# A change to a kernel

A Trainium2 kernel in raw Bass for eight cores. Each change is traced through the code before it is run; then its result is given, and at the end why.

## The inputs

From the reference program:

~~~python
kernel_name = 'mk_sandwich_d1_jaxref_1024_839b81'
~~~

The reference program's inputs, by name, type and shape, before any split over the cores:

~~~text
L0_attn_x: float32 [16, 2048, 1024]
L0_attn_z_q: float32 [1024, 1024]
L0_attn_b_q: float32 [1024]
L0_attn_z_k: float32 [1024, 1024]
L0_attn_b_k: float32 [1024]
L0_attn_w_v: float32 [1024, 1024]
L0_attn_b_v: float32 [1024]
L0_ffn_W_r: float32 [1024, 1024]
L0_ffn_W_k: float32 [1024, 1024]
L0_ffn_W_v: float32 [1024, 1024]
L0_ffn_mu_r: float32 [1024]
L0_ffn_mu_k: float32 [1024]
~~~

## The kernel

This version passes the check below. Parts that the changes do not touch are left out, as marked.

~~~python
import numpy as np
import concourse.bass as bass
import concourse.mybir as mybir
from concourse.bass_utils import run_bass_kernel_spmd
from contextlib import ExitStack
F32 = mybir.dt.float32
BF16 = mybir.dt.bfloat16
AF = mybir.ActivationFunctionType
ALU = mybir.AluOpType
D = 1024
SEQ = 2048
NSEQ = 2
NH = 16
NCH = 8
QB = 512
NQB = SEQ // QB
NKC = SEQ // 128
EPS = 1e-5
NPT = 6
HROW = 80
AHEAD = 1.6
SET_EXP_TANH = 0
SET_LN_EXP = 6
ENGINES = ("t", "v", "s", "g", "y")
class Prog:
    def __init__(self):
        self.ops = {e: [] for e in ENGINES}
        self.cnt = {}
        self.seen = {e: {} for e in ENGINES}
        self.now = 0.0
        self.busy = {e: 0.0 for e in ENGINES}
        self.eta = {}
    def emit(self, eng, fn, waits, sem, inc, d=0.1, lat=0.0):
        need = {}
        at = max(self.now, self.busy[eng])
        for tok in waits:
            if tok is None:
                continue
# ... lines 39 to 46 left out
        tok = None
# ... lines 48 to 53 left out
    def till(self, *toks):
        return max([0.0] + [self.eta.get(t, 0.0) + 0.05 - self.now
                            for t in toks if t is not None])
class Merge:
    def __init__(self, p):
        self.p = p
        self.live = []
        self.n = 0
    def add(self, gen, delay=0.0):
        self.n += 1
        self.live.append([self.p.now + delay, self.n, gen])
    def run(self, until):
        while not until():
            best = min(self.live, key=lambda x: (x[0], x[1]))
            self.p.now = max(self.p.now, best[0])
            try:
                dt = next(best[2])
                best[0] = self.p.now + max(dt, 0.0)
                self.n += 1
                best[1] = self.n
            except StopIteration:
                self.live.remove(best)
                if not self.live:
                    return
def build_nc():
# ... lines 79 to 81 left out
    x_in = nc.dram_tensor("x", [NSEQ, SEQ, D], F32, kind="ExternalInput").ap()
    w_in = {n: nc.dram_tensor(n, [D, D], F32, kind="ExternalInput").ap()
            for n in ["zq", "zk", "wvT", "wrT", "wkT", "wfT"]}
    pp_in = {n: nc.dram_tensor(n, [128, NCH], F32, kind="ExternalInput").ap()
             for n in ["bq", "bk", "mur", "muk"]}
    bv_in = nc.dram_tensor("bv", [128, D], F32, kind="ExternalInput").ap()
    ones_in = nc.dram_tensor("ones", [128, 128], F32,
                             kind="ExternalInput").ap()
    ident_in = nc.dram_tensor("ident", [128, 128], F32,
                              kind="ExternalInput").ap()
    out_d = nc.dram_tensor("out", [NSEQ, SEQ, D], F32,
                           kind="ExternalOutput").ap()
    s_q = [nc.dram_tensor("s_q%d" % s, [NCH, 128, SEQ], BF16,
                          kind="Internal").ap() for s in range(NSEQ)]
    s_k = [nc.dram_tensor("s_k%d" % s, [NCH, 128, SEQ], BF16,
                          kind="Internal").ap() for s in range(NSEQ)]
    s_v = [nc.dram_tensor("s_v%d" % s, [NCH, 128, NKC * 130], BF16,
                          kind="Internal").ap() for s in range(NSEQ)]
    s_att = [nc.dram_tensor("s_att%d" % s, [SEQ, D], BF16,
                            kind="Internal").ap() for s in range(NSEQ)]
    def sb(name, free, dtype, stack=es):
        return stack.enter_context(nc.sbuf_tensor(name, [128, free], dtype))
    w_sb = [sb("w%d" % i, NCH * D, BF16) for i in range(3)]
# ... lines 105 to 110 left out
    SM = {n: i for i, n in enumerate(
# ... lines 112 to 114 left out
    def smcol(name, i=None):
        j = SM[name]
        a = smc[:, j * NCH:(j + 1) * NCH]
        return a if i is None else a[:, i:i + 1]
    C_LNHALF, C_MHALF = 0, 4
    ksl = [sb("ksl%d" % i, SEQ, BF16) for i in range(2)]
    qsl = [sb("qsl%d" % i, QB, BF16) for i in range(2)]
    vsl = [sb("vsl%d" % i, NKC * 130 + 64, BF16) for i in range(2)]
    pt = [sb("pt%d" % i, 1024, BF16) for i in range(NPT)]
    af = [sb("af%d" % i, QB, BF16) for i in range(4)]
    attn_tm = sb("attn_tm", 4 * NH * HROW, BF16)
    rc = sb("rc", 4 * NH, F32)
    att_st = [sb("att_st%d" % i, D, BF16) for i in range(2)]
    psc = [es.enter_context(nc.psum_tensor("psc%d" % i, [128, 1024], F32))
           for i in range(2)]
    p_att = [es.enter_context(nc.psum_tensor("p_att%d" % i, [128, 512], F32))
             for i in range(2)]
    p_fil = [es.enter_context(nc.psum_tensor("p_fil%d" % i, [128, 512], F32))
# ... lines 133 to 136 left out
    bank_free = [None] * 8
    ring = {"n": 8, "at": 0}
    bank_busy = [False] * 8
    bank_at = [0] * 8
    def take_bank():
        idle = [i for i in range(ring["n"]) if not bank_busy[i]]
        if not idle:
            return None
        i = min(idle, key=lambda k: bank_at[k])
        bank_busy[i] = True
        return i
    def give_bank(i, tok):
        ring["at"] += 1
        bank_at[i] = ring["at"]
        bank_busy[i] = False
        bank_free[i] = tok
    sems = {}
    def T(fn, waits=(), inc=0, d=0.217):
        return p.emit("t", fn, waits, "t", inc, d)
    def V(fn, waits=(), d=0.7):
        return p.emit("v", fn, waits, "v", 1, d)
    def S(fn, waits=(), d=0.65):
        return p.emit("s", fn, waits, "s", 1, d)
    def G(fn, waits=(), d=0.7):
        return p.emit("g", fn, waits, "g", 1, d)
    def dma(queue, fn, sem, waits=(), lat=3.0, d=None):
        return p.emit(queue, fn, waits, "d_" + sem, 16,
                      d or (0.5 if queue == "y" else 0.9), lat)
    alone = {"act": True}
    def on_act(ds, dv):
        return alone["act"] and p.busy["s"] + ds < p.busy["v"] + dv
    def pe_ready(ahead=0.25):
        return p.busy["t"] - p.now - ahead
    act_set = {"now": None}
    def need_set(k):
        if act_set["now"] != k:
            act_set["now"] = k
            p.emit("s", lambda s, k=k: s.add_instruction(
                mybir.InstLoadActFuncSet(
                    name=nc.get_next_instruction_name(), act_func_set_id=k,
                    ins=[], outs=[])), (), None, 0)
    def load_w(slot, name, waits=()):
        return dma("g", lambda g: g.dma_start(
            out=w_sb[slot][:].rearrange("p (c d) -> p c d", c=NCH),
            in_=w_in[name].rearrange("(c p) d -> p c d", p=128)),
            "w%d" % slot, waits, 30.0)
    def wchunk(slot, ci, lo, hi):
        return w_sb[slot][:, ci * D + lo:ci * D + hi]
    need_set(SET_LN_EXP)
    tk_c = [dma("g", lambda g: g.dma_start(out=ident_bf[:], in_=ident_in),
                "c0"),
            dma("g", lambda g: g.dma_start(out=ones_bf[:], in_=ones_in),
                "c1")]
    W = {}
    for n in ["bq", "bk", "mur", "muk"]:
        tk_c.append(dma("y", lambda y, n=n: y.dma_start(
            out=smcol(n), in_=pp_in[n]), "c_" + n))
    tk_bv = dma("g", lambda g: g.dma_start(out=bv_row[:], in_=bv_in), "c2")
    tk_cst = V(lambda v: v.memset(cst[:, C_LNHALF:C_LNHALF + 1],
                                  float(np.log(0.5))))
    tk_cst = V(lambda v: v.memset(cst[:, C_MHALF:C_MHALF + 4], -0.5))
    tk_cst = V(lambda v: v.memset(ones_row[:], 1.0 / 128))
    for i in range(2):
        tk_vpad = V(lambda v, i=i: v.memset(
            vsl[i][:, NKC * 130:NKC * 130 + 64], 0.0))
    for i in range(4):
        tk_afpad = V(lambda v, i=i: v.memset(af[i][64:96, :], 0.0))
    es_a = ExitStack()
    xa = [sb("xa%d" % i, D, F32, es_a) for i in range(3)]
    xn_tm = [sb("xn_tm%d" % i, D, BF16, es_a) for i in range(2)]
    xn_fm = [sb("xn_fm%d" % i, NCH * QB, BF16, es_a) for i in range(4)]
# ... lines 208 to 211 left out
    lamb = [sb("lamb%d" % i, QB, F32, es_a) for i in range(4)]
    w8 = [sb("w8_%d" % i, NCH * QB, BF16, es_a) for i in range(3)]
    bh = [sb("bh%d" % i, NCH * QB // 2, BF16, es_a) for i in range(4)]
    a_sc = sb("a_sc", QB, F32, es_a)
    a_scb = [sb("a_scb%d" % i, QB, BF16, es_a) for i in range(2)]
    v_st = [sb("v_st%d" % i, NH * 65, BF16, es_a) for i in range(3)]
    for i in range(3):
        tk_vone = V(lambda v, i=i: v.memset(
            v_st[i][:].rearrange("p (h x) -> p h x", x=65)[:, :, 64:65],
            1.0))
    def first_weights():
        yield p.till(lnA["xtok"][2])
        for slot, n in enumerate(["zk", "wvT", "zq"]):
            W[n] = load_w(slot, n, [lnA["xtok"][2] if n == "zk" else None])
            yield p.till(W[n]) - 1.0
    def norm_setup(which):
        slot, b, zn = (0, "bk", "znk") if which == "k" else (2, "bq", "znq")
        cq, sq, tz, ns = (("cqk", "sqk", "tzk", "nsk") if which == "k"
                          else ("cqq", "sqq", "tzq", "nsq"))
        while ("zk" if which == "k" else "zq") not in W:
            yield 0.3
        wz = W["zk" if which == "k" else "zq"]
        yield p.till(wz)
        bi = take_bank()
        while bi is None:
            yield 0.2
            bi = take_bank()
        tok = A["w8_free"][2]
        for h in range(2):
            t0 = V(lambda v, h=h: v.tensor_mul(
                w8[2][:], w_sb[slot][:, h * 4 * D:(h + 1) * 4 * D],
                w_sb[slot][:, h * 4 * D:(h + 1) * 4 * D]), [wz, tok], 2.3)
            yield p.till(t0)
            for dc in range(NCH):
                for ci in range(4):
                    tok = T(lambda t, dc=dc, ci=ci, h=h: t.matmul(
                        banks[bi][:, h * NCH + dc:h * NCH + dc + 1],
                        w8[2][:, ci * D + dc * 128:ci * D + (dc + 1) * 128],
                        ones_bf[:, 0:1], start=(ci == 0), stop=(ci == 3),
                        skip_group_check=True), [t0, tk_c[1], bank_free[bi]],
                        1 if (ci == 3 and dc == NCH - 1) else 0, 0.06)
            yield p.till(tok)
        A["w8_free"][2] = tok
        tk0 = V(lambda v: v.tensor_copy(smcol("tmp1"),
                                        banks[bi][:, NCH:2 * NCH]),
                [tok, A.get("tmp")], 0.2)
        tk1 = V(lambda v: v.scalar_tensor_tensor(
            smcol(zn), banks[bi][:, 0:NCH], 1e-30, smcol("tmp1"),
            ALU.max, ALU.add), [tk0], 0.2)
        give_bank(bi, tk1)
        tk2 = S(lambda s: s.activation(smcol(zn), smcol(zn), AF.Ln), [tk1],
                0.2)
        tk3 = S(lambda s: s.activation(smcol(zn), smcol(zn), AF.Exp,
                                       scale=0.5), [tk2], 0.2)
        e0 = S(lambda s: s.activation(smcol("tmp0"), smcol(b), AF.Exp,
                                      scale=2.0), tk_c + [A.get("tmp")], 0.2)
        e1 = S(lambda s: s.activation(smcol("tmp1"), smcol(b), AF.Exp,
                                      scale=-2.0), tk_c + [tk1], 0.2)
        yield p.till(e1)
        tk4 = V(lambda v: v.tensor_scalar(smcol(zn), smcol(zn), 1e-15, None,
                                          ALU.max), [tk3], 0.2)
        V(lambda v: v.tensor_scalar(smcol(tz), smcol(zn), 2.0, None,
                                    ALU.mult), [tk4], 0.2)
        V(lambda v: v.tensor_scalar(smcol("m" + tz), smcol(zn), -2.0, None,
# ... lines 276 to 280 left out
        d2 = V(lambda v: v.tensor_add(smcol("tmp0"), smcol("tmp0"),
                                      smcol("tmp1")), [d0], 0.2)
        d3 = V(lambda v: v.tensor_scalar(smcol("tmp0"), smcol("tmp0"), 0.5,
                                         None, ALU.mult), [d2], 0.2)
        d4 = V(lambda v: v.reciprocal(smcol("tmp1"), smcol(zn)), [tk4, d2],
               0.2)
        d5 = V(lambda v: v.tensor_mul(smcol(cq), smcol("tmp0"),
                                      smcol("tmp1")), [d3, d4], 0.2)
        d6 = V(lambda v: v.reciprocal(smcol("tmp1"), smcol("tmp0")),
               [d3, d5], 0.2)
        d7 = V(lambda v: v.tensor_mul(smcol("tmp1"), smcol("tmp1"),
                                      smcol(zn)), [d6], 0.2)
        d8 = V(lambda v: v.scalar_tensor_tensor(
            smcol(ns), smcol("tmp1"), -1.0, smcol(sq), ALU.mult, ALU.mult),
            [d7, d1], 0.2)
        A["tmp"] = d8
        A["norm_" + which] = d8
    A = {"xn": {}, "xnf_free": [None] * 4, "lam": {}, "lam_free":
         [None] * 4, "w8_free": [None] * 3, "w8_i": 0, "w8_busy":
         [False] * 3, "tail": [], "v_free": [None] * 3, "bh_free":
         [None] * 4, "xa_free": [None] * 3, "xtm_free": [None, None],
         "st_i": 0, "kst": {}, "vst": {}, "qst": {}, "done": {},
         "sc_free": None, "sc_busy": False, "ev": {}, "v_busy": [False] * 3, "scb_free": [None, None], "dg_free": None,
         "a_mv_free": [None, None], "proj_done": {}, "used": {}, "tails": 0,
         "bh_busy": {0: False, 2: False}}
    lnA = {"xtok": {}}
    def load_xa(s, b, tt):
        n = (s * NQB + b) * 4 + tt
        i = n % 3
        lnA["xtok"][n] = dma("y", lambda y: y.dma_start(
            out=xa[i][:], in_=x_in[s, b * QB + tt * 128:
                                   b * QB + (tt + 1) * 128, :]),
            "xa%d" % i, [A["xa_free"][i]], 6.0)
    def a_ln(s, b, gap):
        par = b % 2
        mv, sm = a_mv[par], a_sm[par]
        base = (s * NQB + b) * 4
        tk_mv = []
        mvt = mv[:].rearrange("p (t k) -> p t k", k=2)
        for tt in range(4):
            n = base + tt
            if n not in lnA["xtok"]:
                load_xa(s, b, tt)
            yield p.till(lnA["xtok"][n])
            st = a_st[tt]
            tk = []
            for h in range(2):
                tk.append(V(lambda v, h=h, st=st, i=n % 3: v.bn_stats(
                    st[:, h * 6:(h + 1) * 6],
                    xa[i][:, h * 512:(h + 1) * 512]),
                    [lnA["xtok"][n]], 0.68))
                yield gap
            tk_mv.append(V(lambda v, st=st, tt=tt: v.bn_aggr(
                mv[:, tt * 2:tt * 2 + 2],
                st[:].rearrange("p (k x) -> p k x", x=6)),
                tk + [A["a_mv_free"][par]], 0.2))
            ve = V(lambda v, tt=tt: v.tensor_scalar(
                sm[:, tt:tt + 1], mv[:, tt * 2 + 1:tt * 2 + 2], EPS, None,
# ... lines 339 to 348 left out
            tk_n = V(lambda v, i=n % 3, j=j, tt=tt: v.tensor_scalar(
                xn_tm[j][:], xa[i][:], sm[:, 4 + tt:5 + tt],
                sm[:, 8 + tt:9 + tt], ALU.mult, ALU.add),
                [nm, A["xtm_free"][j]], 0.82)
            A["xa_free"][n % 3] = tk_n
            yield gap
            A["xtm_free"][j] = dma("y", lambda y, j=j, tt=tt:
                                   y.dma_start_transpose(
                xn_fm[b][:].rearrange("p (c t) -> p c t", c=NCH)
                [:, :, tt * 128:(tt + 1) * 128], xn_tm[j][:]),
                "xp%d" % j, [tk_n, A["xnf_free"][b]], 3.0, 1.3)
            A["xn"].setdefault((s, b), []).append(A["xtm_free"][j])
            n2 = n + 3
            if n2 < (s + 1) * NQB * 4:
                load_xa(s, (n2 // 4) % NQB, n2 % 4)
        r4 = sm[:, 4:8]
        u = sm[:, 12:16]
# ... lines 366 to 371 left out
        A["a_mv_free"][par] = l4
        yield p.till(A["dg_free"])
        ld = None
        for tt in range(4):
            ld = V(lambda v, tt=tt: v.tensor_scalar(
# ... lines 377 to 392 left out
        A["lam"][(s, b)] = tl
    def group(lhs, rhs, waits, late, extra=None):
        bi = take_bank()
        while bi is None:
            yield 0.1
            bi = take_bank()
        tok = None
        yield p.till(*waits, bank_free[bi])
        if extra:
            T(lambda t, bi=bi: t.matmul(
                banks[bi], extra[0], extra[1], start=True, stop=False,
                skip_group_check=True),
                list(waits) + [extra[2], tk_cst, bank_free[bi]])
        for ci in range(NCH):
            while p.busy["t"] > p.now + (AHEAD if late() else 0.25):
                yield pe_ready(AHEAD if late() else 0.25)
            tok = T(lambda t, ci=ci, bi=bi: t.matmul(
                banks[bi], lhs(ci), rhs(ci),
                start=(ci == 0 and not extra),
                stop=(ci == NCH - 1), skip_group_check=True),
                list(waits) + [bank_free[bi]], 1 if ci == NCH - 1 else 0)
            fill["n"] += 1
            yield 0.0
# ... lines 416 to 419 left out
        slot = 0 if which == "k" else 2
        cq, sq, ns = (("cqk", "sqk", "nsk") if which == "k"
                      else ("cqq", "sqq", "nsq"))
        wt = W["zk" if which == "k" else "zq"]
# ... lines 424 to 433 left out
        for dc in range(NCH):
# ... lines 435 to 442 left out
    def ball_evict(un, dc, bi, tok, cq, sq, ns):
# ... lines 444 to 451 left out
        if on_act(0.63, 0.41):
            un["tok"][dc] = S(lambda s_: s_.activation(
                w8[wi][:, dc * QB:(dc + 1) * QB],
                w8[wi][:, dc * QB:(dc + 1) * QB], AF.Identity,
                scale=smcol(cq, dc), bias=smcol(sq, dc)), [tu], 0.63)
        else:
            un["tok"][dc] = V(lambda v: v.tensor_scalar(
                w8[wi][:, dc * QB:(dc + 1) * QB],
                w8[wi][:, dc * QB:(dc + 1) * QB],
                smcol(cq, dc), smcol(sq, dc), ALU.mult, ALU.add),
                [tu], 0.41)
        A["ev"][(s, b)] = A["ev"].get((s, b), 0) + 1
        if A["ev"][(s, b)] == 2 * NCH:
            A["lam_free"][b] = tu
    def a_proj_v(s, b, late):
        xf = xn_fm[b][:].rearrange("p (c t) -> p c t", c=NCH)
        for tt in range(4):
            j = (b * 4 + tt) % 3
            tk = []
            while A["v_busy"][j]:
                yield 0.2
            A["v_busy"][j] = True
            for hf in range(2):
                for dt in group(
                        lambda ci, tt=tt: xf[:, ci:ci + 1, tt * 128:
                                             (tt + 1) * 128].squeeze(1),
                        lambda ci, hf=hf: wchunk(1, ci, hf * 512,
                                                 (hf + 1) * 512),
                        A["xn"][(s, b)] + [W["wvT"]], late,
                        (ones_row[:], bv_row[:, hf * 512:(hf + 1) * 512],
                         tk_bv) if s == 0 else None):
                    yield dt
                bi, tok = group_out.pop()
                M.add(v_evict(s, b * 4 + tt, j, hf, bi, tok, tk))
    def v_evict(s, kc, j, hf, bi, tok, tk):
        vv = v_st[j][:].rearrange("p (h x) -> p h x", x=65)
        yield p.till(tok)
        dst = vv[:, hf * 8:(hf + 1) * 8, 0:64]
        src = banks[bi].rearrange("p (h x) -> p h x", x=64)
        if s == 0 and on_act(0.6, 0.69):
            te = S(lambda s_: s_.activation(dst, src, AF.Identity),
                   [tok, A["v_free"][j], tk_vone], 0.6)
        elif s == 0:
            te = V(lambda v: v.tensor_copy(dst, src),
                   [tok, A["v_free"][j], tk_vone], 0.69)
        else:
            te = V(lambda v: v.tensor_tensor(
                dst, src, bv_row[:, hf * 512:(hf + 1) * 512].rearrange(
                    "p (h x) -> p h x", x=64), ALU.add),
                [tok, tk_bv, A["v_free"][j], tk_vone], 0.69)
        give_bank(bi, te)
        tk.append(te)
        if len(tk) < 2:
            return
        A["v_free"][j] = dma("g", lambda g: g.dma_start(
            out=s_v[s][:, :, kc * 130:(kc + 1) * 130].rearrange(
                "a p x -> p a x"),
            in_=v_st[j][:].rearrange("p (a x) -> p a x", x=130)),
            "vst%d" % j, tk, 8.0)
        A["vst"][(s, j)] = A["v_free"][j]
        A["v_n"] = A.get("v_n", 0) + 1
        A["v_busy"][j] = False
    def a_proj(units, late, gap):
        for which, s, b in units:
            while len(A["xn"].get((s, b), ())) < 4 or (
                    which != "v" and (s, b) not in A["lam"]):
                yield gap
            while {"k": "zk", "v": "wvT", "q": "zq"}[which] not in W:
                yield 0.3
            if which == "v":
                gen = a_proj_v(s, b, late)
            else:
                gen = a_proj_ball(s, b, which, late)
            for dt in gen:
                yield dt
            A["used"].setdefault((s, b), set()).add(which)
            if len(A["used"][(s, b)]) == 3:
                A["xnf_free"][b] = ("t", p.cnt["t"])
                A["proj_done"][(s, b)] = True
            if s == 1 and b == NQB - 1:
                slot = {"k": 0, "v": 1, "q": 2}[which]
                n = ["wkT", "wrT", "wfT"][slot]
                W[n] = load_w(slot, n, [("t", p.cnt["t"])])
    def a_lns(s, gap):
        for b in range(NQB):
            while s > 0 and ((s - 1, b) not in A["proj_done"] or
                             A["ev"][(s - 1, b)] < 2 * NCH):
                yield 0.5
            for d in a_ln(s, b, gap):
                yield d
    tail_at = [0.0]
    def act_slot(ahead, every):
        while p.now < tail_at[0] or p.busy["s"] > p.now + ahead[0]:
            yield max(tail_at[0] - p.now, p.busy["s"] - p.now - ahead[0],
                      0.05)
        tail_at[0] = p.now + every[0]
    def a_tail_half(un, h, ahead, every):
        which, wi = un["which"], un["wi"]
        wt = w8[wi]
        tz = "tzk" if which == "k" else "tzq"
        HB = NCH * QB // 2
        hb = bh[un["bh"] + h]
        a = wt[:, h * HB:(h + 1) * HB]
        while any(h * 4 + k not in un["tok"] for k in range(4)):
            yield 0.5
        tin = [un["tok"][h * 4 + k] for k in range(4)]
# ... lines 558 to 606 left out
    def a_tail(un, ahead, every):
        s, b, which, wi = un["s"], un["b"], un["which"], un["wi"]
        wt = w8[wi]
# ... lines 610 to 618 left out
        tok = None
        for dc in range(NCH):
# ... lines 621 to 632 left out
        yield p.till(tok)
        while A["sc_busy"]:
            yield 0.2
        A["sc_busy"] = True
        sc, scb = a_sc, a_scb[wi % 2]
        q1 = S(lambda s_, bi=bi: s_.activation(
            sc[:], banks[bi], AF.Ln, scale=0.25, bias=1.0),
            [tok, A["sc_free"]])
        give_bank(bi, q1)
        yield p.till(q1)
# ... lines 643 to 648 left out
        q4 = S(lambda s_: s_.activation(
            scb[:], sc[:], AF.Exp, scale=-1.0,
            bias=cst[:, C_LNHALF:C_LNHALF + 1]),
            [q3, tk_cst, A["scb_free"][wi % 2]])
        A["sc_free"] = q4
        yield p.till(q4)
        w3 = wt[:].rearrange("p (c t) -> p c t", c=NCH)
        fin = V(lambda v: v.tensor_tensor(
            w3, w3, scb[:].unsqueeze(1).broadcast_to([128, NCH, QB]),
            ALU.mult), [q4], 2.3)
        A["scb_free"][wi % 2] = fin
        A["sc_busy"] = False
        dst = s_k[s] if which == "k" else s_q[s]
        A["w8_free"][wi] = dma("g", lambda g: g.dma_start(
            out=dst[:, :, b * QB:(b + 1) * QB].rearrange("c p t -> p c t"),
            in_=w3), "w8_%d" % wi, [fin], 7.0)
        A[which + "st"][(s, b)] = A["w8_free"][wi]
        A["w8_busy"][wi] = False
        A["bh_busy"][un["bh"]] = False
        A["done"][(s, b, which)] = True
    def a_tails(n, ahead, every):
        while n:
            base = 2 * (A["tails"] % 2)
            if not A["tail"] or A["bh_busy"][base]:
                yield 0.5
                continue
            un = A["tail"].pop(0)
            un["bh"], un["tw"] = base, []
            A["bh_busy"][base] = True
            A["tails"] += 1
            n -= 1
            M.add(a_tail_half(un, 0, ahead, every))
            M.add(a_tail_half(un, 1, ahead, every))
            M.add(a_tail(un, ahead, every))
            yield 0.5
    B = {"exp": {}, "pv": {}, "pvg": {}, "g": 0, "qk": {}, "evac": {}, "ld": {},
         "tr": {}, "attn_free": None, "att_store": {}, "blk": {},
         "ast_free": [None, None], "af_free": [None] * 4, "pairs": 0}
    def pair_of(i):
        return i // 32, (i // 8) % 4, i % 8
    def emit_loads(i):
        s, qb, pr = pair_of(i)
        sl = i % 2
        vw = [A["vst"][(s, j)] for j in range(3)]
        if i == 0:
            tk = [first_keys(b) for b in range(NQB - 1)]
        else:
            kw = [A["kst"][(s, b)] for b in range(NQB)]
            tk = [dma("y", lambda y: y.dma_start(
                out=ksl[sl][:], in_=s_k[s][pr, :, :]), "ksl%d" % sl,
                kw + [B["qk"].get(i - 2)])] * NQB
        tq = dma("y", lambda y: y.dma_start(
            out=qsl[sl][:], in_=s_q[s][pr, :, qb * QB:(qb + 1) * QB]),
            "qsl%d" % sl, [A["qst"][(s, qb)], B["qk"].get(i - 2)])
        tv = dma("y", lambda y: y.dma_start(
            out=vsl[sl][:, 0:NKC * 130], in_=s_v[s][pr, :, :]),
            "vsl%d" % sl, vw + [B["pv"].get(i - 2), tk_vpad])
        B["ld"][i] = (tk, tq, tv)
    def first_keys(b):
        return dma("y", lambda y: y.dma_start(
            out=ksl[0][:, b * QB:(b + 1) * QB],
            in_=s_k[0][0, :, b * QB:(b + 1) * QB]), "kfirst%d" % b,
            [A["kst"][(0, b)]])
    def ready(i):
        s, qb, pr = pair_of(i)
        return ((s, qb, "q") in A["done"] and (
            i == 0 or all((s, b, "k") in A["done"] for b in range(NQB))))
    def emit_qk(g):
        i, c = divmod(g, 16)
        sl = i % 2
        reg = psc[g % 2]
        tk, tq, _ = B["ld"][i]
        wt = [tk[c // 4], tq, B["exp"].get(g - 2)]
        if g < 2:
            wt += [bank_free[2 + 2 * (g % 2)], bank_free[3 + 2 * (g % 2)]]
        T(lambda t: t.matmul(
            reg[:, 0:512], ksl[sl][0:64, c * 128:(c + 1) * 128],
            qsl[sl][0:64, :], start=True, stop=True,
            skip_group_check=True), wt, 0, 0.2)
        tok = T(lambda t: t.matmul(
            reg[:, 512:1024], ksl[sl][64:128, c * 128:(c + 1) * 128],
            qsl[sl][64:128, :], start=True, stop=True,
            skip_group_check=True), (), 1, 0.21)
        B["qkg"] = tok
        B["q"][g] = tok
        if c == 15:
            B["qk"][i] = tok
    B["q"] = {}
    def emit_exp(g):
        B["exp"][g] = S(lambda s: s.activation(
            pt[g % NPT][:], psc[g % 2][:], AF.Exp, scale=0.125),
            [B["q"][g], B["pvg"].get(g - NPT)], 1.03)
    def emit_pv(g):
        i, c = divmod(g, 16)
        sl = i % 2
        wt = [B["exp"][g], B["ld"][i][2]]
        if c == 0:
            wt += B["evac"].get(i - 1, [bank_free[6], bank_free[7]])
        po = pt[g % NPT]
        T(lambda t: t.matmul(
            p_att[0][:, :], vsl[sl][:, c * 130:c * 130 + 128],
            po[:, 0:512], start=(c == 0), stop=(c == 15),
            skip_group_check=True), wt)
        tok = T(lambda t: t.matmul(
            p_att[1][:, :], vsl[sl][:, c * 130 + 65:c * 130 + 193],
            po[:, 512:1024], start=(c == 0), stop=(c == 15),
            skip_group_check=True), (), 1)
        B["pvg"][g] = tok
        if c == 15:
            B["pv"][i] = tok
    PVPOS = [3 + 0.8 * c for c in range(16)]
    def attention():
        emit_loads(0)
        emit_qk(0)
        emit_qk(1)
        for i in range(64):
            s, qb, pr = pair_of(i)
            done = 0
            for c in range(16):
                g = i * 16 + c
                B["g"] = g
                emit_exp(g)
                if c == 2 and i + 1 < 64:
                    while not ready(i + 1):
                        yield 0.2
                    emit_loads(i + 1)
                if i == 0 and c == 9:
                    while (0, 3, "k") not in A["done"]:
                        yield 0.2
                    B["ld"][0][0].append(first_keys(3))
                while c >= 3 and i and i - 1 not in B["evac"]:
                    yield 0.1
                while done < 16 and PVPOS[done] <= c + 1e-6:
                    emit_pv(i * 16 + done)
                    done += 1
                yield p.till(B["exp"][g]) - 0.2
                if g + 2 < 64 * 16:
                    emit_qk(g + 2)
                yield 0.0
            M.add(pair_out(i))
            B["pairs"] = i + 1
    def pair_out(i):
        s, qb, pr = pair_of(i)
        yield p.till(B["pv"][i])
        ev = []
        tt3 = attn_tm[:].rearrange("p (t h x) -> p t h x", t=4, h=NH)
        for h in range(2):
            k = (i % 2) * 2 + h
            a = af[k]
            ev.append(V(lambda v, h=h, a=a: v.tensor_copy(
                a[0:65, :], p_att[h][0:65, :]),
                [B["pv"][i], B["af_free"][k], tk_afpad], 0.68))
        B["evac"][i] = ev
        while pr == 0 and qb + s > 0 and ((s, qb - 1) if qb else
                                          (s - 1, NQB - 1)) \
                not in B["att_store"]:
            yield 0.2
        for h in range(2):
            k = (i % 2) * 2 + h
            head = pr * 2 + h
            B["af_free"][k] = dma(
                "y", lambda y, a=af[k], head=head: y.dma_start_transpose(
                    tt3[:, :, head:head + 1, :].squeeze(2), a[0:HROW, :]),
                "af%d" % k,
                [ev[h], B["attn_free"] if pr == 0 else None], 2.5, 1.2)
        if pr == 7:
            B["blk"][(s, qb)] = list(B["af_free"])
            M.add(b_norm(s, qb))
    def b_norm(s, qb):
        yield p.till(*B["blk"][(s, qb)])
        tt3 = attn_tm[:].rearrange("p (t h x) -> p t h x", t=4, h=NH)
        t1 = V(lambda v: v.reciprocal(
            rc[:].rearrange("p (t h) -> p t h", t=4),
            tt3[:, :, :, 64:65].squeeze(3)),
            B["blk"][(s, qb)] + [B["attn_free"]], 0.56)
        for tt in range(4):
            j = tt % 2
# ... lines 826 to 831 left out
            B["attn_free"] = tn
            B["ast_free"][j] = dma("g", lambda g, tt=tt, j=j: g.dma_start(
                out=s_att[s][qb * QB + tt * 128:qb * QB + (tt + 1) * 128,
                             :], in_=att_st[j][:]), "ast%d" % j, [tn], 4.0)
            yield p.till(B["ast_free"][1 - j])
        B["att_store"][(s, qb)] = list(B["ast_free"])
    C = {}
    def c_alloc():
# ... lines 840 to 866 left out
        c["c1"] = {}
    def rstd(dst, ve, mv, eps, waits):
        t1 = V(lambda v: v.tensor_scalar(
            ve, mv[:].rearrange("p (t k) -> p t k", k=2)[:, :, 1:2]
            .squeeze(2), eps, None, ALU.add), waits, 0.17)
        return G(lambda g: g.tensor_tensor(
            dst, ve, cst[:, C_MHALF:C_MHALF + 4], ALU.pow), [t1])
    def stats(src, st, mv, tt, waits):
        tk = []
        for h in range(2):
            tk.append(V(lambda v, h=h: v.bn_stats(
                st[:, h * 6:(h + 1) * 6], src[:, h * 512:(h + 1) * 512]),
                waits, 0.69))
        return V(lambda v: v.bn_aggr(
            mv[:, tt * 2:tt * 2 + 2],
            st[:].rearrange("p (k x) -> p k x", x=6)), tk, 0.21)
    def c_first(n, s, b):
        while (s, b) not in B["att_store"]:
            yield 0.5
        x1 = [C["x1"][(n % 3) * 4 + tt] for tt in range(4)]
        ld = []
# ... lines 888 to 899 left out
        tk = []
# ... lines 901 to 910 left out
        tk = []
# ... lines 912 to 953 left out
        C["c1"][n] = tx
    def mixed(dst, mu, n, waits):
        xf = C["xf"][:].rearrange("p (c t) -> p c t", c=NCH)
        cur = xf[:, :, 16:528]
        td = None
        for h in range(2):
            hs = slice(h * 4, h * 4 + 4)
            td = V(lambda v, hs=hs: v.tensor_sub(
                dst[:, hs, :], xf[:, hs, 15:527], cur[:, hs, :]),
                C["c1"][n] + [C["halo"]] + waits, 1.22)
            yield p.till(td)
        te = None
        for ci in range(NCH):
# ... lines 967 to 1018 left out
    def gate(bi, tok, j, hf, got):
        yield p.till(tok)
        while C["t_busy"][j][hf]:
            yield 0.2
        C["t_busy"][j][hf] = True
        need_set(SET_EXP_TANH)
        got["t"] = S(lambda s: s.activation(
            C["t"][j][:, hf * 512:(hf + 1) * 512], banks[bi], AF.Tanh,
            scale=0.5), [tok, C["t_free"][j][hf]], 0.6)
        give_bank(bi, got["t"])
# ... lines 1029 to 1045 left out
    def c_second(n, s, b, late):
        while n not in C["mixk"]:
# ... lines 1048 to 1052 left out
        for dc in range(NCH):
# ... lines 1054 to 1062 left out
        while n not in C["mixr"]:
            yield 0.2
        tk4 = []
        for tt in range(4):
# ... lines 1067 to 1070 left out
            for hf in range(2):
# ... lines 1072 to 1094 left out
                M.add(gated(bi, tok, tt, j, hf, got, tg, tk4,
                            lambda t4, tt: c_last(n, s, b, t4, tt)))
    def c_last(n, s, b, tk, tt):
        sm = C["sm"][n % 3]
        k = (n % 3) * 4 + tt
# ... lines 1100 to 1103 left out
        nm, c2 = sm[:, 28 + tt:29 + tt], sm[:, 20 + tt:21 + tt]
        t0 = V(lambda v: v.tensor_scalar(ve, mv[:, 1:2], 4 * EPS, None,
                                         ALU.add), [tk], 0.16)
        r4 = G(lambda g: g.tensor_tensor(
            rs, ve, cst[:, C_MHALF:C_MHALF + 1], ALU.pow), [t0])
        yield p.till(r4)
        t1 = V(lambda v: v.scalar_tensor_tensor(
# ... lines 1111 to 1113 left out
        if on_act(1.06, 0.75):
            t3 = S(lambda s_: s_.activation(x1[:], x1[:], AF.Identity,
                                            bias=nm), [t2], 1.06)
        else:
            t3 = V(lambda v: v.tensor_scalar(x1[:], x1[:], nm, None,
                                             ALU.add), [t2], 0.75)
# ... lines 1120 to 1122 left out
        C["g_free"][tt] = t4
        C["x1_free"][k] = dma("g", lambda g: g.dma_start(
            out=out_d[s, r0:r0 + 128, :], in_=x1[:]), "out%d" % k, [t4], 4.0)
        C["out_n"] = C.get("out_n", 0) + 1
        if C["out_n"] % 4 == 0:
            C["fin_%d" % n] = True
    order_c = [(s, b) for s in range(NSEQ) for b in range(NQB)]
    def c_firsts():
        for n, (s, b) in enumerate(order_c):
            while n >= 3 and "fin_%d" % (n - 3) not in C:
                yield 0.5
            for dt in c_first(n, s, b):
                yield dt
    def c_seconds(late):
        for n, (s, b) in enumerate(order_c):
            for dt in c_second(n, s, b, late):
                yield dt
    M = Merge(p)
    for src, dst in [("mur", "murm1"), ("muk", "mukm1")]:
        V(lambda v, src=src, dst=dst: v.tensor_scalar(
            smcol(dst), smcol(src), -1.0, 1.0, ALU.mult, ALU.add), tk_c, 0.2)
    ahead, every = [3.0], [0.0]
    for tt in range(3):
        load_xa(0, 0, tt)
    M.add(first_weights())
    M.add(norm_setup("k"))
    M.add(a_lns(0, 0.2))
    M.add(a_proj([("k", 0, 0), ("v", 0, 0), ("k", 0, 1), ("v", 0, 1),
                  ("q", 0, 0), ("k", 0, 2), ("v", 0, 2), ("v", 0, 3),
                  ("k", 0, 3)], lambda: True, 0.5))
    M.add(norm_setup("q"))
    M.add(a_tails(5, ahead, every))
    M.run(lambda: len(A["done"]) >= 4 and "k" in A["used"].get((0, 3), ())
          and A["v_n"] == 16 and not any(bank_busy[2:]))
    ring["n"] = 2
    alone["act"] = False
    ahead[0], every[0] = 0.7, 4.4
    fill["n"] = 0
    M.add(attention())
    M.add(a_lns(1, 0.5))
    units = [("q", 0, b) for b in range(1, NQB)]
    for b in range(NQB):
        units += [("k", 1, b), ("v", 1, b), ("q", 1, b)]
    M.add(a_proj(units, lambda: fill["n"] < 960 * B["g"] / 400, 0.5))
    M.add(a_tails(11, ahead, every))
    M.run(lambda: len(A["done"]) == 16)
    now = list(p.cnt.items())
    for e in ("v", "y", "g"):
        p.emit(e, None, now, None, 0)
    es_a.close()
    c_alloc()
    g0 = B["g"]
    fill["n"] = 0
    M.add(c_firsts())
    M.add(c_mixes())
    M.add(c_seconds(lambda: B["pairs"] == 64 or fill["n"] < 1200 *
                    (B["g"] - g0) / (1023 - g0)))
    M.run(lambda: 63 in B["evac"])
    ring["n"] = 8
    alone["act"] = True
    for i in range(2):
        bank_free[2 + i] = bank_free[4 + i] = B["exp"][1023]
        bank_free[6 + i] = B["evac"][63][i]
    M.run(lambda: False)
    out_toks = [(n, v) for n, v in p.cnt.items() if n.startswith("d_out")]
    p.emit("g", None, out_toks, None, 0)
    p.emit("g", None, [(n, v) for n, v in p.cnt.items()
                       if n.startswith("d_")], None, 0)
    for n in p.cnt:
        sems[n] = es.enter_context(nc.semaphore("sem_" + n))
    with nc.Block() as block, \
            nc.allow_low_precision(
                reason="bf16 intermediates; validated vs tolerance"):
        def replay(name, eng):
            for ws, fn, sem, inc in p.ops[name]:
                ws = list(ws)
                if fn is None:
                    for n, val in ws:
                        eng.wait_ge(sems[n], val)
                    continue
                for n, val in ws[:-1]:
                    eng.wait_ge(sems[n], val)
                if ws and name == "t":
                    eng.wait_ge(sems[ws[-1][0]], ws[-1][1])
                    ws = []
# ... lines 1208 to 1215 left out
        def _(t):
            replay("t", t)
        @block.vector
        def _(v):
            replay("v", v)
        @block.scalar
        def _(s):
            replay("s", s)
        @block.sync
        def _(y):
            replay("y", y)
        @block.gpsimd
        def _(g):
            replay("g", g)
# ... lines 1230 to 1234 left out
    def pp(v):
        return np.ascontiguousarray(
            np.asarray(v, f32).reshape(NCH, 128).T)
# ... lines 1238 to 1255 left out
    for core in range(8):
# ... lines 1257 to 1263 left out
~~~

## The check

Each version is built for the chip and then run in the instruction-level simulator with its race detector on. The run must end, and the outputs must be finite and agree with the reference within bounds. A version can fail by a data race, a semaphore race, a deadlock, NaN or inf, wrong values, a read of memory that it has not written, or a refusal by the build. The simulator fills memory that was never written with NaN and refuses most reads of bytes that still belong to an earlier tile.

## Change 1, to the kernel above

~~~diff
--- before.py
+++ after.py
@@ -179,7 +179,7 @@
         return dma("g", lambda g: g.dma_start(
             out=w_sb[slot][:].rearrange("p (c d) -> p c d", c=NCH),
             in_=w_in[name].rearrange("(c p) d -> p c d", p=128)),
-            "w%d" % slot, waits, 30.0)
+            "w%d" % slot, waits, 33.0)
     def wchunk(slot, ci, lo, hi):
         return w_sb[slot][:, ci * D + lo:ci * D + hi]
     need_set(SET_LN_EXP)
@@ -236,22 +236,24 @@
         while bi is None:
             yield 0.2
             bi = take_bank()
-        tok = A["w8_free"][2]
+        tok = A["pt_free"]
         for h in range(2):
-            t0 = V(lambda v, h=h: v.tensor_mul(
-                w8[2][:], w_sb[slot][:, h * 4 * D:(h + 1) * 4 * D],
-                w_sb[slot][:, h * 4 * D:(h + 1) * 4 * D]), [wz, tok], 2.3)
+            t0 = None
+            for ci in range(4):
+                wc = w_sb[slot][:, (h * 4 + ci) * D:(h * 4 + ci + 1) * D]
+                t0 = V(lambda v, wc=wc, ci=ci: v.tensor_mul(
+                    pt[ci][:], wc, wc), [wz, tok], 0.62)
             yield p.till(t0)
             for dc in range(NCH):
                 for ci in range(4):
                     tok = T(lambda t, dc=dc, ci=ci, h=h: t.matmul(
                         banks[bi][:, h * NCH + dc:h * NCH + dc + 1],
-                        w8[2][:, ci * D + dc * 128:ci * D + (dc + 1) * 128],
+                        pt[ci][:, dc * 128:(dc + 1) * 128],
                         ones_bf[:, 0:1], start=(ci == 0), stop=(ci == 3),
                         skip_group_check=True), [t0, tk_c[1], bank_free[bi]],
                         1 if (ci == 3 and dc == NCH - 1) else 0, 0.06)
             yield p.till(tok)
-        A["w8_free"][2] = tok
+        A["pt_free"] = tok
         tk0 = V(lambda v: v.tensor_copy(smcol("tmp1"),
                                         banks[bi][:, NCH:2 * NCH]),
                 [tok, A.get("tmp")], 0.2)
@@ -299,18 +301,20 @@
          [None] * 4, "w8_free": [None] * 3, "w8_i": 0, "w8_busy":
          [False] * 3, "tail": [], "v_free": [None] * 3, "bh_free":
          [None] * 4, "xa_free": [None] * 3, "xtm_free": [None, None],
-         "st_i": 0, "kst": {}, "vst": {}, "qst": {}, "done": {},
-         "sc_free": None, "sc_busy": False, "ev": {}, "v_busy": [False] * 3, "scb_free": [None, None], "dg_free": None,
+         "st_i": 0, "kst": {}, "vst": {}, "vblk": {}, "qst": {}, "done": {},
+         "sc_free": None, "sc_busy": False, "pt_free": None, "ev": {}, "v_busy": [False] * 3, "scb_free": [None, None], "dg_free": None,
          "a_mv_free": [None, None], "proj_done": {}, "used": {}, "tails": 0,
          "bh_busy": {0: False, 2: False}}
-    lnA = {"xtok": {}}
+    lnA = {"xtok": {}, "at": 0.0}
     def load_xa(s, b, tt):
         n = (s * NQB + b) * 4 + tt
         i = n % 3
+        at = max(p.now, lnA["at"], p.till(A["xa_free"][i]) + p.now)
+        lnA["at"] = at + (6.0 if p.now < 110 else 3.0)
         lnA["xtok"][n] = dma("y", lambda y: y.dma_start(
             out=xa[i][:], in_=x_in[s, b * QB + tt * 128:
                                    b * QB + (tt + 1) * 128, :]),
-            "xa%d" % i, [A["xa_free"][i]], 6.0)
+            "xa%d" % i, [A["xa_free"][i]], lnA["at"] - p.now + 1.0)
     def a_ln(s, b, gap):
         par = b % 2
         mv, sm = a_mv[par], a_sm[par]
@@ -508,9 +512,10 @@
                 "a p x -> p a x"),
             in_=v_st[j][:].rearrange("p (a x) -> p a x", x=130)),
             "vst%d" % j, tk, 8.0)
-        A["vst"][(s, j)] = A["v_free"][j]
-        A["v_n"] = A.get("v_n", 0) + 1
         A["v_busy"][j] = False
+        if kc % 4 == 3:
+            A["vblk"][(s, kc // 4)] = list(A["v_free"])
+            A["vst"][s] = list(A["v_free"])
     def a_proj(units, late, gap):
         for which, s, b in units:
             while len(A["xn"].get((s, b), ())) < 4 or (
@@ -689,30 +694,39 @@
     def emit_loads(i):
         s, qb, pr = pair_of(i)
         sl = i % 2
-        vw = [A["vst"][(s, j)] for j in range(3)]
-        if i == 0:
-            tk = [first_keys(b) for b in range(NQB - 1)]
-        else:
-            kw = [A["kst"][(s, b)] for b in range(NQB)]
-            tk = [dma("y", lambda y: y.dma_start(
-                out=ksl[sl][:], in_=s_k[s][pr, :, :]), "ksl%d" % sl,
-                kw + [B["qk"].get(i - 2)])] * NQB
         tq = dma("y", lambda y: y.dma_start(
             out=qsl[sl][:], in_=s_q[s][pr, :, qb * QB:(qb + 1) * QB]),
             "qsl%d" % sl, [A["qst"][(s, qb)], B["qk"].get(i - 2)])
+        if i == 0:
+            B["ld"][i] = ({}, tq, {})
+            return
+        kw = [A["kst"][(s, b)] for b in range(NQB)]
+        tk = dma("y", lambda y: y.dma_start(
+            out=ksl[sl][:], in_=s_k[s][pr, :, :]), "ksl%d" % sl,
+            kw + [B["qk"].get(i - 2)])
         tv = dma("y", lambda y: y.dma_start(
             out=vsl[sl][:, 0:NKC * 130], in_=s_v[s][pr, :, :]),
-            "vsl%d" % sl, vw + [B["pv"].get(i - 2), tk_vpad])
-        B["ld"][i] = (tk, tq, tv)
-    def first_keys(b):
-        return dma("y", lambda y: y.dma_start(
-            out=ksl[0][:, b * QB:(b + 1) * QB],
-            in_=s_k[0][0, :, b * QB:(b + 1) * QB]), "kfirst%d" % b,
-            [A["kst"][(0, b)]])
+            "vsl%d" % sl, A["vst"][s] + [B["pv"].get(i - 2), tk_vpad])
+        B["ld"][i] = (dict.fromkeys(range(NQB), tk), tq,
+                      dict.fromkeys(range(NQB), tv))
+    def first_pair():
+        for b in range(NQB):
+            while (0, b, "k") not in A["done"]:
+                yield 0.2
+            B["ld"][0][0][b] = dma("y", lambda y, b=b: y.dma_start(
+                out=ksl[0][:, b * QB:(b + 1) * QB],
+                in_=s_k[0][0, :, b * QB:(b + 1) * QB]), "kfirst%d" % b,
+                [A["kst"][(0, b)]])
+            while (0, b) not in A["vblk"]:
+                yield 0.2
+            B["ld"][0][2][b] = dma("y", lambda y, b=b: y.dma_start(
+                out=vsl[0][:, b * 520:(b + 1) * 520],
+                in_=s_v[0][0, :, b * 520:(b + 1) * 520]), "vfirst%d" % b,
+                A["vblk"][(0, b)] + [tk_vpad])
     def ready(i):
         s, qb, pr = pair_of(i)
-        return ((s, qb, "q") in A["done"] and (
-            i == 0 or all((s, b, "k") in A["done"] for b in range(NQB))))
+        return ((s, qb, "q") in A["done"] and (s, NQB - 1) in A["vblk"] and
+                all((s, b, "k") in A["done"] for b in range(NQB)))
     def emit_qk(g):
         i, c = divmod(g, 16)
         sl = i % 2
@@ -737,11 +751,11 @@
     def emit_exp(g):
         B["exp"][g] = S(lambda s: s.activation(
             pt[g % NPT][:], psc[g % 2][:], AF.Exp, scale=0.125),
-            [B["q"][g], B["pvg"].get(g - NPT)], 1.03)
+            [B["q"][g], B["pvg"].get(g - NPT, A["pt_free"])], 1.03)
     def emit_pv(g):
         i, c = divmod(g, 16)
         sl = i % 2
-        wt = [B["exp"][g], B["ld"][i][2]]
+        wt = [B["exp"][g], B["ld"][i][2][min(c + 1, 15) // 4]]
         if c == 0:
             wt += B["evac"].get(i - 1, [bank_free[6], bank_free[7]])
         po = pt[g % NPT]
@@ -759,6 +773,9 @@
     PVPOS = [3 + 0.8 * c for c in range(16)]
     def attention():
         emit_loads(0)
+        M.add(first_pair())
+        while 0 not in B["ld"][0][0]:
+            yield 0.2
         emit_qk(0)
         emit_qk(1)
         for i in range(64):
@@ -772,10 +789,10 @@
                     while not ready(i + 1):
                         yield 0.2
                     emit_loads(i + 1)
-                if i == 0 and c == 9:
-                    while (0, 3, "k") not in A["done"]:
-                        yield 0.2
-                    B["ld"][0][0].append(first_keys(3))
+                while i == 0 and min(c + 2, 15) // 4 not in B["ld"][0][0]:
+                    yield 0.2
+                while i == 0 and min(c + 1, 15) // 4 not in B["ld"][0][2]:
+                    yield 0.2
                 while c >= 3 and i and i - 1 not in B["evac"]:
                     yield 0.1
                 while done < 16 and PVPOS[done] <= c + 1e-6:
@@ -1147,14 +1164,15 @@
     M.add(first_weights())
     M.add(norm_setup("k"))
     M.add(a_lns(0, 0.2))
-    M.add(a_proj([("k", 0, 0), ("v", 0, 0), ("k", 0, 1), ("v", 0, 1),
-                  ("q", 0, 0), ("k", 0, 2), ("v", 0, 2), ("v", 0, 3),
-                  ("k", 0, 3)], lambda: True, 0.5))
+    M.add(a_proj([("k", 0, 0), ("k", 0, 1), ("v", 0, 0), ("v", 0, 1),
+                  ("k", 0, 2), ("q", 0, 0), ("k", 0, 3), ("v", 0, 2),
+                  ("v", 0, 3)], lambda: True, 0.5))
     M.add(norm_setup("q"))
     M.add(a_tails(5, ahead, every))
-    M.run(lambda: len(A["done"]) >= 4 and "k" in A["used"].get((0, 3), ())
-          and A["v_n"] == 16 and not any(bank_busy[2:]))
+    M.run(lambda: (0, 2, "k") in A["done"] and (0, 0, "q") in A["done"]
+          and "k" in A["used"].get((0, 3), ()))
     ring["n"] = 2
+    M.run(lambda: not any(bank_busy[2:]))
     alone["act"] = False
     ahead[0], every[0] = 0.7, 4.4
     fill["n"] = 0
~~~

### Trace

1. The diff, hunk by hunk.
- `load_w`: latency estimate 30 to 33, model only.
- `norm_setup`: scratch moves from `w8[2]` to `pt[0..3]`; one 4096-wide multiply becomes four 1024-wide ones; `A["pt_free"]` replaces `A["w8_free"][2]`.
- `A`: adds `vblk` and `pt_free`. `load_xa`: a new estimate only.
- `v_evict`: drops `v_n`, records `vblk` and `vst[s]` when `kc % 4 == 3`.
- `emit_loads`: pair 0 loads only `qsl`; `first_pair` loads `ksl[0]` and `vsl[0]` in four blocks, with semaphores `kfirst0..3` and `vfirst0..3`.
- `ready`: also asks for `vblk`. `emit_exp`: fallback token. `emit_pv`: per-block V token. `attention`: new guards.
- Driver: new unit order, phase end split into two `M.run` calls.

2. `norm_setup` shapes. `wc = w_sb[slot][:, (h*4+ci)*D : +D]` is 1024 bf16 columns and `pt[ci]` has 1024. For h=1, ci=3 the slice is 7168..8192, the end of `w_sb`. Matmul reads `pt[ci][:, dc*128:(dc+1)*128]`, ending at 1024. Both lambdas bind `ci`, and the multiply binds `wc`. `t0` is the fourth multiply's token; the Vector semaphore counts one per instruction, so that value includes the first three. Round h=1 waits `tok`, the last matmul of h=0, which carries inc 1 at ci=3, dc=7. Matmuls complete in program order (the Trainium skill, TensorE page), so reuse of `pt` is ordered.

3. Can the k and q setups overlap on `pt`? q starts only once `"zq" in W` and its load estimate has passed. `first_weights` issues `zk`, then `wvT` and `zq`, these two each near the end of the previous load's 33 us estimate, so k has written `A["pt_free"]` some tens of microseconds earlier in model time. The token q reads is then k's last matmul. Parts of `norm_setup` are left out, but the printed line `tok = A["pt_free"]` suffices here.

4. `pt` against attention. `emit_exp(g)` for g=0..5 finds no `pvg` and takes `A["pt_free"]`. Attention is added after `(0,0,"q")` is done; that the q projection waits for the q norm is in left-out lines of `a_proj_ball`, but the q ball uses `cqq` and the model time of the tail is far later. For g=6, PV 0 was emitted at c=3 (`PVPOS[0]=3`), so the fallback is not used. At c=15 PV 9 is needed, and 13 is already out by c=14. `pt[0]` thus has a write ordered after the norm matmuls.

5. `vblk` tokens. Slots are `j = kc % 3`. At kc=3 the list holds slot 0 from kc=3, slot 1 from kc=1, slot 2 from kc=2; kc=0 shares slot 0's semaphore with a lower value. Is an older tile's store possibly not yet emitted? Each `v_evict` has one yield, to its group's token time; the groups follow each other on TensorE, so wake times rise with kc and ties go by age. Kc=1 and kc=2 are emitted first. At kc=15: slots 0, 1, 2 hold 15, 13, 14, and lower tiles are under earlier values.

6. Two stores in flight on one `vst` semaphore would let a wait pass early, as the Trainium skill warns on its DMA page. The store of kc+3 waits `tk`, whose evictions wait `A["v_free"][j]`, the store of kc. So they never overlap, and each wait has one meaning.

7. `first_pair` ranges. Block b of V is columns b*520..(b+1)*520, four chunks of 130, written by stores 4b..4b+3, covered by `A["vblk"][(0, b)]`. K block b is 512 columns, covered by `kst(0,b)`, which exists once `done` is set. The lambdas bind `b`.

8. PV reads. The second matmul reads c*130+65..c*130+193, so 63 columns of chunk c+1. At c=2 it ends at 453, block 0. At c=3 it ends at 583, block 1: `min(4,15)//4 = 1`. Block 0 was waited for at c=0 by the same in-order queue. C=7 takes 2, c=11 takes 3. C=15 ends at 2143, inside 2144; the pad memset is ordered by `tk_vpad` on every `vfirst` load.

9. Missing dictionary keys? `emit_qk(g+2)` at loop index c uses block (c+2)//4 for c up to 13, guarded by `min(c + 2, 15) // 4`; from c=14 it is pair 1, loaded at c=2. The first two calls use block 0, guarded before. PV index done is at most (c-3)/0.8, which is c or less for c up to 15, hence `min(c + 1, 15) // 4` covers it; blocks arrive in rising order.

10. Reload of slot 0 for pair 2 waits `B["qk"][0]` and `B["pv"][0]`, both set during pair 0. QK waited for all four K blocks and PV for all four V blocks, so the overwrite follows every first load.

11. Two `a_proj` generators may now be live, since the phase can end with v(0,2) and v(0,3) unissued. `group_out.pop()` runs in the same `next` call that ends the group; the append itself is in left-out lines, after the last printed yield. Interleaved groups sit in separate banks, and the Trainium skill's zero region is one bank, so one `start` does not clear the other. `used` reaches length 3 only after both generators issued their matmuls, and `("t", p.cnt["t"])` then covers them. `proj_done` gates `a_lns(1)`. If v(1,0) ran early, `v_busy` still protects slots, and `v_free` would only hold later tokens.

12. Phase end. `ring["n"] = 2` stops new takes of banks 2..7; the second `M.run` drains holders; QK 0/1 wait `bank_free[2..5]`, PV 0 waits 6 and 7. Holders wait only for tokens, engine time or, in `a_tail`, for `sc_busy` while owning a bank as printed, and the owner of `sc_busy` needs no further bank, so two banks still drain. `a_tails(5)` and `a_tails(11)` together take 16 units; pop and `bh_busy` have no yield between them.

13. Deadlock. Every wait names a token already emitted, so queue order agrees with one global order. In the merge, `ready(1)` waits for k(0,3) and V block 3, both made by generators that do not wait on attention. At `len(A["done"]) == 16`, v(0,2) and v(0,3) are finished, because `a_ln(1, b)` needed `proj_done`.

14. Weighing. No fault was found. The riskiest access is the PV read across a block edge of `vsl[0]`, closed by `B["ld"][i][2][min(c + 1, 15) // 4]`; next is `pt` reuse, closed by the `A["pt_free"]` fallback. The remaining doubt lies in the left-out parts of `a_proj_ball` and `a_tail` with two projections live. The forecast is a pass.

Verdict before the run: it passes the check (chance of passing: 86 in 100).

### Result

The version passed the check.

## Why change 1 passed

A near version failed with a data race:

~~~text
RaceCondition: Single-core race (core 0)
READ(vsl0) without proper synchronization with prior op WRITE(vsl0) that updates sem_d_vfirst3 to 16, but this READ only waited on sem_d_vfirst3 >= 0. The prior op is SDMA packets on HWDGE queue of SP (qSPDynamicHW) engines 0,1,2,3,4,5,6,7,8,9,10,11,12,13,14,15 (#54 on engine 0).
Prior Instruction I-12878 :  SP DMACopy out=[dt.bfloat16@vsl0_set+1560:[[2144, 128], [1, 520]]] in=[dt.bfloat16@s_v0_set+1560:[[2080, 128], [1, 520]]] queue=qSPDynamicHW mode=Copy oob_is_err=True cce_op=AluOpType.bypass single_packet=False ant_dge_precooked=True  update:S[sem_d_vfirst3]+=16
[cut]
~~~

From that version to this one:

~~~diff
--- before.py
+++ after.py
@@ -756,5 +756,5 @@
         i, c = divmod(g, 16)
         sl = i % 2
-        wt = [B["exp"][g], B["ld"][i][2][c // 4]]
+        wt = [B["exp"][g], B["ld"][i][2][min(c + 1, 15) // 4]]
         if c == 0:
             wt += B["evac"].get(i - 1, [bank_free[6], bank_free[7]])
@@ -792,5 +792,5 @@
                 while i == 0 and min(c + 2, 15) // 4 not in B["ld"][0][0]:
                     yield 0.2
-                while i == 0 and c // 4 not in B["ld"][0][2]:
+                while i == 0 and min(c + 1, 15) // 4 not in B["ld"][0][2]:
                     yield 0.2
                 while c >= 3 and i and i - 1 not in B["evac"]:
~~~

The easiest place to break was the PV read of `vsl[0]` for pair 0. The first kernel filled that tile with one load and one token. The change splits it into four `vfirst` loads of 520 columns, each with its own semaphore.

The second matmul of chunk c reads `c * 130 + 65` to `c * 130 + 193`, which takes 63 columns of chunk c+1. At c = 3, 7 and 11 this crosses into the next block. For c = 11 the columns are 1495..1623, and block 3 starts at 1560.

`B["ld"][i][2][min(c + 1, 15) // 4]` picks block 3 there. The guard in `attention` with the same index ensures that the token exists before `emit_pv` asks for it.

The near version used `c // 4`, which is 2 at c = 11. Its message names the load at `vsl0_set+1560` and a reader that "only waited on sem_d_vfirst3 >= 0". The reading instruction is cut from the message; chunk 11's second matmul is the likely one.

The deciding rule is that a read needs waits that cover every load whose bytes it touches. It comes from the message, and the Trainium skill's DMA page agrees: only the full completion count shows that data has landed.

The trace in hindsight. Step 8 decided it: it ran the overhang by hand at c = 3, 7, 11 and 15, and step 9 showed that the guard covers every PV index. Its numbers recount correctly (583 against 520, 2143 inside 2144).



Step 3 took part of its order from load estimates. Step 4 on the q norm, step 11 on where `group_out` is filled and step 12 on holders of banks rested partly on left-out lines. The pass settles those doubts for the simulated program, not for a chip.

To carry over. When one load is split into blocks with separate semaphores, compute each reader's full column range, overhang included, and check that its wait and the guard that issues it use the block of the last column read, and that every earlier block it touches is covered by its own wait or an earlier one on its engine.
